# A change to a kernel

A Trainium2 kernel in Tile. Each change is traced through the code before it is run; then its result is given, and at the end why.

## The inputs

The reference program's inputs, by name, type and shape:

~~~text
L0_attn_x: float32 [16, 512, 128]
L0_attn_wave_w: float32 [16, 128]
L0_attn_wave_b: float32 [16]
L0_attn_kernel_w: float32 [512, 128]
L0_attn_kernel_b: float32 [512]
L0_attn_out_w: float32 [128, 128]
L0_ffn_w12: float32 [8, 512, 128]
L0_ffn_w3: float32 [8, 128, 256]
L0_ffn_gate_w: float32 [8, 128]
L0_c: float32 [16, 128]
L0_wmod: float32 [128, 768]
~~~

## The kernel

This version passes the check below. Parts that the changes do not touch are left out, as marked.

~~~python
from contextlib import ExitStack
import concourse.bass as bass
import concourse.tile as tile
from concourse import mybir
from concourse.masks import make_identity
from concourse._compat import with_exitstack
from concourse.ap import dram_disjoint_views
FP = mybir.dt.float32
BF = mybir.dt.bfloat16
F16 = mybir.dt.float16
I16 = mybir.dt.int16
I32 = mybir.dt.int32
U8 = mybir.dt.uint8
AF = mybir.ActivationFunctionType
ALU = mybir.AluOpType
AX = mybir.AxisListType
PSUM = bass.MemoryType.PSUM
B, L, C = 16, 512, 128
H, K = 8, 64
E, FF = 8, 256
P = 128
NT = L // P
BW = 8
NA = L // BW
NE = K + 1
NCOL = L + 2 * NE
FAR = 1.0e5
TIE = 2.0 ** -19
GRID = 32.0
LN_EPS = 1e-5
MIN_FREQ, MAX_FREQ = 1.0, 16.0
D = C // H
NQ = H // 2
GB = 4
NG = B // GB
NP = GB // 2
GR = GB * BW
PADB = 5
# ... lines 39 to 45 stand in the diff
@with_exitstack
def adaln_kernel(
    ctx: ExitStack,
    tc: tile.TileContext,
    x: bass.AP,
    wave_wT: bass.AP,
    wave_b: bass.AP,
    kernel_wT: bass.AP,
    kernel_b: bass.AP,
    out_wT: bass.AP,
    w12T: bass.AP,
    w3T: bass.AP,
    gate_wT: bass.AP,
    cT: bass.AP,
    wmod: bass.AP,
    pos: bass.AP,
    lower: bass.AP,
    out: bass.AP,
):
    nc = tc.nc
    V, S, G, T = nc.vector, nc.scalar, nc.gpsimd, nc.tensor
    def pool(name, bufs, **kw):
        return ctx.enter_context(tc.tile_pool(name=name, bufs=bufs, **kw))
    const = pool("const", 1)
    dram = pool("dram", 1, space=bass.MemoryType.DRAM)
    ps_v = pool("ps_v", 2, space=PSUM)
    ps_y = pool("ps_y", 1, space=PSUM)
    ps_m = pool("ps_m", 3, space=PSUM)
    big = pool("big", 1)
    attn_scope = ExitStack()
    work = attn_scope.enter_context(tc.tile_pool(name="work", bufs=2))
    setup_scope = ExitStack()
    setup = setup_scope.enter_context(tc.tile_pool(name="setup", bufs=1))
    def vtile(name):
        return ps_v.tile([P, 2, L], FP, tag="v", name=name)
    def mtile(name):
        return ps_m.tile([P, L], FP, tag="m", name=name)
    def load(name, src, shape, eng=None):
        t = const.tile(shape, FP, name=name)
        (eng or nc.sync).dma_start(t, src)
        return t
    xrows = x.rearrange("b (a r) d -> (b a) (r d)", r=BW)
    def load_x(p):
        t = work.tile([P, BW, C], FP, tag="xin", name="xin")
        nc.sync.dma_start(t, xrows[p * P : (p + 1) * P].rearrange("p (r d) -> p r d", r=BW))
        return t
    c_sb = load("c_sb", cT, [P, B])
    xins = [load_x(0), load_x(1)]
    wm_sb = setup.tile([P, 6 * C], FP, tag="wm", name="wm_sb")
# ... lines 95 to 97 left out
    ident = const.tile([P, P], FP, name="ident")
    make_identity(nc, ident)
    sc = const.tile([P, B], FP, name="sc")
    S.activation(sc, c_sb, AF.Sigmoid)
    V.tensor_tensor(sc, sc, c_sb, ALU.mult)
    gpt = vtile("gpt")
    gp = gpt.rearrange("p n t -> p (n t)")[0:B]
    T.matmul(gp[:, 0 : 4 * C], sc, wm_sb[:, 0 : 4 * C], start=True, stop=True)
    T.matmul(gp[:, 4 * C : 6 * C], sc, wm_sb[:, 4 * C : 6 * C], start=True, stop=True)
    modr = setup.tile([B, 6, C], FP, tag="modr", name="modr")
    S.copy(modr.rearrange("b m c -> b (m c)"), gp[:, 0 : 6 * C])
    mod_d = dram.tile([B, 6, C], FP, name="mod_d")
    gsg = setup.tile([B, C], FP, tag="gsg", name="gsg")
    V.tensor_scalar(modr[:, 1:5:3, :], modr[:, 1:5:3, :], 1.0, None, ALU.add)
    nc.sync.dma_start(mod_d[:, 0:2], modr[:, 0:2])
    for m in (2, 5):
# ... lines 114 to 116 left out
        S.activation(g, g, AF.Abs)
# ... lines 118 to 120 left out
    def rstd(rs, var, src):
        t = src.tile(list(rs.shape), FP, tag="t", name="t")
        ve = src.tile(list(rs.shape), FP, tag="ve", name="ve")
        ri, ti, vi = rs.bitcast(I32), t.bitcast(I32), ve.bitcast(I32)
        return [
            lambda: V.tensor_scalar(ve, var, LN_EPS, None, ALU.add),
            lambda: V.tensor_scalar(ti, vi, 1, None, ALU.arith_shift_right),
            lambda: V.tensor_scalar(ri, ti, -1.0, float(0x5F3759DF), ALU.mult, ALU.add),
# ... lines 129 to 140 left out
    def later(fn):
        if paced:
            late.append(fn)
# ... lines 144 to 149 left out
    class Group:
        def __init__(self, g):
            self.g, self.rws, self.zcs, self.turned = g, {}, {}, 0
        def begin(self):
            self.hT = big.tile([P, GB, NA, BW], FP, tag="hT", name="hT", bufs=2)
# ... lines 155 to 157 left out
            for p in range(NP):
                bc = work.tile([P, 2, C], FP, tag="bc1", name="bc")
                for n in range(2):
                    b = self.g * GB + 2 * p + n
                    nc.sync.dma_start(
                        bc[n * NA : (n + 1) * NA],
                        mod_d[b : b + 1, 0:2, :].to_broadcast([NA, 2, C]),
                    )
                self.bc.append(bc)
# ... lines 167 to 178 left out
        def scale(self, p, h):
            for r in (2 * h, 2 * h + 1):
                S.activation(
# ... lines 182 to 184 left out
        def modulate(self, p, h, k, eng=G):
            u = self.u[p][:, h * BW // 2 : (h + 1) * BW // 2]
            eng.tensor_tensor(
                u, u, self.bc[p][:, 1 - k : 2 - k, :].to_broadcast([P, BW // 2, C]),
                (ALU.mult, ALU.add)[k],
            )
        def store(self, p):
            u = self.u[p]
            z_d = zds[self.g, p] = dram.tile([2, NQ, L + BW, 2 * D], FP, name=f"z_d{self.g}_{p}")
            for n in range(2):
                ps = slice(n * NA, (n + 1) * NA)
# ... lines 196 to 203 left out
        def turn(self, p, h):
            hr = BW // 2
            tp = mtile("htp").rearrange("p (r b a) -> p r b a", r=hr, b=2)
            for k in range(hr):
                T.transpose(
                    tp[:, k].rearrange("p b a -> p (b a)"), self.u[p][:, h * hr + k, :], ident
                )
            later(lambda: self.turned_by(tp, p, h))
        def turned_by(self, tp, p, h):
            hr = BW // 2
            for n in range(2):
                S.copy(
                    self.hT[:, 2 * p + n, :, h * hr : (h + 1) * hr],
# ... lines 217 to 219 left out
        def pieces(self, eng=G):
# ... lines 221 to 237 left out
            out += [Work(lambda p=p, h=h: self.turn(p, h), pe=0.7, act=1.3, lag=1) for p, h in two]
            out += [Work(lambda p=p: self.store(p)) for p in range(NP)]
            return out
        def waves(self):
            wt = mtile("wt")
            for b in range(GB):
                T.matmul(
                    wt[32 * b : 32 * b + 32], wv_sb[:, b % 2, :],
                    self.hT[:, b].rearrange("p c r -> p (c r)"), start=True, stop=True,
                    skip_group_check=True,
                )
            self.wr = work.tile([P, L], FP, tag="ev", name="wr", bufs=3)
            later(lambda: S.activation(self.wr, wt, AF.Identity, bias=wvb_sb))
        def gates(self):
            tp = mtile("wtp").rearrange("p (i t) -> p i t", i=NT)
            for i in range(NT):
                T.transpose(tp[:, i, :], self.wr[:, i * P : (i + 1) * P], ident)
# ... lines 255 to 259 left out
            later(lambda: S.activation(self.tokens(self.f), tv[:, :, :, 0:H], AF.Sigmoid))
            later(lambda: S.activation(self.tokens(self.vl), tv[:, :, :, H : 2 * H], AF.Tanh))
# ... lines 262 to 283 left out
        def center(self, k):
            rfp, vcp = self.parts(R_RF, 4), self.parts(R_C, 4)
            if k == 0:
                rel = crel.unsqueeze(1).unsqueeze(3).to_broadcast([P, GB, NT, H])
# ... lines 288 to 293 left out
            if k == 1:
                rel = crel.unsqueeze(1).unsqueeze(3).to_broadcast([P, GB, NT, H])
# ... lines 296 to 307 left out
        def rows(self, b):
            tp = mtile("rtp").bitcast(BF)[:, 0:L].rearrange("p (i t) -> p i t", i=NT)
            for i in range(NT):
                T.transpose(tp[:, i, :], prm[:, b * NT + i].rearrange("p q r -> p (q r)"), idb)
            rw = self.rws[b] = work.tile([P, L], BF, tag="rw", name="rw", bufs=2 * GB)
            later(lambda: S.copy(rw, tp.rearrange("p i t -> p (i t)")))
        def ends(self, b, k):
            if k == 0:
                za = self.za = work.tile([P, 2, 2, 32], FP, tag="za", name="za")
                for s, (c, r) in enumerate(((0, 0), (NA - 1, BW - 1))):
                    V.tensor_scalar(za[:, s], hm[:, s], self.hT[:, b, c, r : r + 1], None, ALU.mult)
                zc = self.zcs[b] = work.tile([P, 2, P], FP, tag="zc", name="zc", bufs=2 * GB)
                G.memset(zc, 0.0)
                return
            zp, zc = mtile("zp")[:, 0:P], self.zcs[b]
            T.transpose(zp, self.za.rearrange("p s n k -> p (s n k)"), ident)
            for s in range(2):
                ps = slice(64 * s, 64 * s + 64)
                later(lambda ps=ps, s=s: S.copy(zc[ps, s, :], zp[ps]))
# ... lines 327 to 346 left out
    def kernel_values(gr, q, k):
        kd_ = kds[q % 2]
        kp = mtile("kp")
        T.matmul(
            kp, kw[:, q].rearrange("p k n -> p (k n)"),
            gr.hT[:, :, 16 * k : 16 * k + 16].rearrange("p b c r -> p c b r"), start=True, stop=True,
        )
        later(lambda: kernel_rows(kp, q, k))
    def kernel_rows(kp, q, k):
        kd_ = kds[q % 2]
        ev = work.tile([P, L], FP, tag="ev", name="ev", bufs=3)
        S.activation(ev, kp, AF.Identity, bias=kbc[:, q : q + 1])
        cols = slice(1 + 16 * k, 17 + 16 * k)
        nc.sync.dma_start(kd_[2 * PADB : KROWS - 2 * PADB, cols].rearrange("p c t -> p (c t)"), ev)
        for o, p0 in ((0, 0), (KROWS - 2 * PADB, P - 2)):
            nc.sync.dma_start(
                kd_[o : o + 2 * PADB, cols].rearrange("(k n) c t -> n k (c t)", n=2),
                ev[p0 : p0 + 2].unsqueeze(1).to_broadcast([2, PADB, L]),
            )
    def load_kernel(q, k):
# ... lines 367 to 370 left out
        row = 2 * (PADB + K // 2 + a0 - s1)
        src = bass.AP(
            kd_.tensor, kd_.offset + row * KW + s1 * GR,
# ... lines 374 to 379 left out
    kw = const.tile([P, NQ, K, 2], FP, name="kw")
    S.copy(
        kw.rearrange("p q k n -> p q n k"), kwr.rearrange("p (q n) k -> p q n k", n=2)
    )
    kbc = const.tile([P, NQ], FP, name="kbc")
# ... lines 385 to 388 left out
    zero = const.tile([P, 193], FP, name="zero")
    G.memset(zero, 0.0)
# ... lines 391 to 394 left out
    for kt in kts:
        G.memset(kt, 0.0)
# ... lines 397 to 406 left out
    idb = const.tile([P, P], BF, name="idb")
    V.tensor_copy(idb, ident)
    negn = const.tile([P, P], BF, name="negn")
    V.tensor_scalar(negn, ident, -SUB, None, ALU.mult)
    ones = const.tile([P, P], FP, name="ones")
    G.memset(ones, 1.0)
    wv_sb = const.tile([P, 2, 32], FP, name="wv_sb")
    wvb_sb = const.tile([P, 1], FP, name="wvb_sb")
    G.memset(wv_sb, 0.0)
    G.memset(wvb_sb, 0.0)
# ... lines 417 to 425 left out
    toki = const.tile([P, NT], I32, name="toki")
    G.iota(toki, pattern=[[P, NT]], base=0, channel_multiplier=1)
    tok = const.tile([P, NT], FP, name="tok")
    V.tensor_copy(tok, toki)
    crel = const.tile([P, NT], FP, name="crel")
    V.tensor_scalar(crel, tok, -1.0, float(L // 2), ALU.mult, ALU.add)
    gt_sb = load("gt_sb", gate_wT, [P, E])
    lower_sb = load("lower_sb", lower, [P, E * E])
    ow = const.tile([P, 2, C], FP, name="ow")
# ... lines 435 to 439 left out
    kd = const.tile([P, NQ, 2, 2, K // 2], FP, name="kd")
# ... lines 441 to 447 left out
    bd = const.tile([P, NQ], FP, name="bd")
    bnx = const.tile([P, NQ], FP, name="bnx")
    G.memset(bnx, 0.0)
# ... lines 451 to 460 left out
    par = const.tile([P, 1], FP, name="par")
# ... lines 462 to 464 left out
    npar = const.tile([P, 1], FP, name="npar")
    V.tensor_scalar(npar, par, -1.0, 1.0, ALU.mult, ALU.add)
    hsel = const.tile([P, 2, 2 * D], FP, name="hsel")
# ... lines 468 to 478 left out
    G.iota(pi, pattern=[[0, 1]], base=0, channel_multiplier=1)
# ... lines 480 to 482 left out
    for o in range(0, P, 32):
        V.tensor_scalar(s8[o : o + 32], pf[o : o + 32], float(-o), 8.0, ALU.add, ALU.mult)
# ... lines 485 to 488 left out
    for r in range(NV):
        V.tensor_scalar(jt[:, r : r + 1], a8, float(r - L // 2), None, ALU.add)
    t1 = setup.tile([P, NV + 3, NR], FP, tag="t5", name="t1")
    G.memset(t1, 0.0)
    for n in range(2):
        V.tensor_scalar(
            t1[:, 0:NV, R_RF + n : R_L : 4], jt.unsqueeze(2).to_broadcast([P, NV, 3]),
            odd[:, n : n + 1], None, ALU.mult,
        )
        V.tensor_copy(
            t1[:, 0:NV, R_C + n : R_L : 4],
            odd[:, n : n + 1].unsqueeze(2).to_broadcast([P, NV, 3]),
        )
    for k, val in enumerate((GRID, -GRID, -TIE)):
# ... lines 503 to 506 left out
    sg = setup.tile([P, 1], FP, tag="t7", name="sg")
    V.tensor_scalar(sg, msk, -1.0, 1.0, ALU.mult, ALU.add)
    V.tensor_scalar(sg[64:P], sg[64:P], -1.0, None, ALU.mult)
    ed = setup.tile([P, 1], FP, tag="t8", name="ed")
    V.tensor_scalar(ed[0:64], s8[0:64], 248.0, None, ALU.subtract)
    V.tensor_copy(ed[64:P], s8[64:P])
    V.tensor_tensor(ed, ed, sg, ALU.mult)
    for qd in range(4):
        ps, n, right = slice(32 * qd, 32 * qd + 32), qd % 2, qd >= 2
        V.tensor_copy(t1[ps, I_E, R_RF + n : R_L : 4], ed[ps].to_broadcast([32, 3]))
        V.tensor_copy(t1[ps, I_E, R_L + n : R_ONE : 2], sg[ps].to_broadcast([32, 3]))
        V.memset(t1[ps, I_0, R_RF + n : R_L : 4], -float(L // 2))
        V.memset(t1[ps, I_0, R_C + n : R_L : 4], -1.0 if right else 1.0)
        vals = (-GRID, GRID + 32.0, TIE) if right else (GRID, -GRID, -TIE)
        for k, val in enumerate(vals):
            V.memset(t1[ps, I_E : I_0 + 1, R_ONE + k : R_ONE + k + 1], val)
    nm = setup.tile([P, 1], FP, tag="t9", name="nm")
    V.tensor_scalar(nm, msk, -1.0, 1.0, ALU.mult, ALU.add)
    V.tensor_scalar(t1[:, I_E, R_ONE : R_ONE + 3], t1[:, I_E, R_ONE : R_ONE + 3], nm, None, ALU.mult)
    V.tensor_scalar(msk, msk, 64.0, None, ALU.mult)
    V.tensor_tensor(t1[:, I_E, R_ONE : R_ONE + 1], t1[:, I_E, R_ONE : R_ONE + 1], msk, ALU.add)
    V.memset(t1[0:64, I_F, R_ONE : R_ONE + 1], 1.0)
    for n, m in ((0, npar), (1, par)):
        fr = t1[64:P, I_F, R_F + n : R_F + 6 : 2]
        V.tensor_scalar(fr, ones[64:P, 0:3], m[64:P], -1.0, ALU.mult, ALU.mult)
    t4 = setup.tile([P, NV + 3, NQ, NR], BF, tag="t10", name="t4")
    V.tensor_copy(t4, t1.unsqueeze(2).to_broadcast([P, NV + 3, NQ, NR]))
    vt = const.tile([P, NV + 3, P], BF, name="vt")
    for o in range(0, NV + 3, 4):
        tp = mtile("tp").bitcast(BF)[:, 0 : 4 * P].rearrange("p (i t) -> p i t", i=4)
        for i in range(4):
            T.transpose(tp[:, i, :], t4[:, o + i].rearrange("p q r -> p (q r)"), idb)
        S.copy(vt[:, o : o + 4, :], tp)
    hm = const.tile([P, 2, 2, 32], FP, name="hm")
    for n, m in ((0, npar), (1, par)):
        for s in range(2):
            V.tensor_scalar(hm[:, s, n, :], ones[:, 0:32], m, None, ALU.mult)
    prm = const.tile([P, GB * NT, NQ, NR], BF, name="prm")
    G.memset(prm, 0.0)
    V.memset(prm[:, :, :, R_ONE : R_ONE + 3], 1.0)
    for f in first.taps():
        f.fn()
    for k in range(4):
        kernel_values(first, 1, k)
    setup_scope.close()
    cell = attn_scope.enter_context(tc.tile_pool(name="cell", bufs=2))
    lo_t = dram.tile([E * REG, 2 + C], FP, name="lo_d")
# ... lines 554 to 567 stand in the diff
        return [lambda e=e: piece(e) for e in range(E)]
    tri = const.tile([P, P], BF, name="tri")
    G.memset(tri, 1.0)
    G.affine_select(tri, tri, pattern=[[1, P]], compare_op=ALU.is_gt, fill=0.0, base=0, channel_multiplier=-1)
    oneb = const.tile([P, P], BF, name="oneb")
    G.memset(oneb, 1.0)
    regi = const.tile([P, 2, E], I32, name="regi")
    G.iota(regi, pattern=[[0, 2], [REG, E]], base=0, channel_multiplier=0)
    reg0 = const.tile([P, 2, E], FP, name="reg0")
    V.tensor_copy(reg0, regi)
    run = const.tile([P, 2, E], FP, name="run")
    V.tensor_copy(run, reg0)
    def counting(name, n, step, base):
        t = const.tile([P, n], I32, name=name + "i")
        G.iota(t, pattern=[[step, n]], base=base, channel_multiplier=0)
        f = const.tile([P, n], FP, name=name)
        V.tensor_copy(f, t)
        return f
    xm5 = counting("xm5", E, 1, 2 - (E - 1))
# ... lines 587 to 593 stand in the diff
        zi = cell.tile([P, BW + 1, 2 * D], FP, tag="zi", name="zi", bufs=4)
        src = zds[g, b // 2][b % 2, q]
        for n in range(2):
            zn = zi[n:P:2]
            nc.sync.dma_start(zn[:, 0:BW, :], src[0:L].rearrange("(a r) d -> a r d", r=BW))
            nc.sync.dma_start(
                zn[:, BW : BW + 1, :],
                src[BW : L + BW].rearrange("(a r) d -> a r d", r=BW)[:, 0:1, :],
            )
        return zi
    def mask_z(zi):
        dz = cell.tile([P, BW, 2 * D], FP, tag="dz", name="dz", bufs=4)
        return [
            lambda: G.tensor_tensor(zi, zi, hsel[:, 0:1, :].to_broadcast([P, BW + 1, 2 * D]), ALU.mult),
            lambda: G.tensor_tensor(dz, zi[:, 1 : BW + 1], zi[:, 0:BW], ALU.subtract),
        ], (zi[:, 1 : BW + 1], dz)
    ENDS = ((0, 0), (1, NA - CL))
    class Cells:
        def __init__(self, gr, q, p):
            self.gr, self.q, self.p = gr, q, p
            self.clip = [None, None]
        def load(self):
            self.zi = [load_z(self.gr.g, self.q, 2 * self.p + n) for n in range(2)]
        def mask(self, k):
            if k == 0:
                made = [mask_z(zi) for zi in self.zi]
                self.zt = [m[1] for m in made]
                self.masks = [f for m in made for f in m[0]]
            self.masks[k]()
        def begin(self):
            self.rw = [self.gr.rws[2 * self.p + n] for n in range(2)]
            self.prev, self.ready = None, []
        def row_group(self, n):
            o = 32 * ((self.q + 2 * n) % NQ)
            return slice(o, o + 32)
        def values(self, j):
            v = self.v = vtile("v")
            for n in range(2):
                g = self.row_group(n)
                T.matmul(v[:, n, :], vt[g, j, :], self.rw[n][g], start=True, stop=True)
            self.new = None
            if j < BW:
                n8 = cell.tile([P, 2, L], U8, tag="n8", name="n8", bufs=3)
                S.activation(n8, v, AF.Relu)
                self.new = cell.tile([P, 2, L], I16, tag="nk", name="nk", bufs=3)
                G.tensor_scalar(self.new, n8, 64.0, 64.0, ALU.mult, ALU.add)
        def kernel(self, j):
            kt = kts[self.q % 2]
            if j == 0:
                self.kc = cell.tile([P, 2, L], FP, tag="kc", name="kc", bufs=1)
# ... lines 644 to 647 left out
            src = bass.AP(
# ... lines 649 to 651 left out
            S.copy(self.kc.rearrange("p n (c r) -> p n c r", r=BW)[:, :, :, r0 : r0 + nr], src)
        def subtract(self, j):
            prev, self.prev = self.prev, self.new
            if j:
                for n in range(2):
                    T.matmul(
                        self.v[:, n, :], negn, prev[:, n, :].bitcast(F16), start=False, stop=True,
                        skip_group_check=True,
                    )
        def taps(self, j):
# ... lines 662 to 664 left out
            w = cell.tile([P, 2, L], FP, tag="w", name="w")
            V.scalar_tensor_tensor(w, v, -0.5, self.kc, ALU.is_gt, ALU.mult)
            xx = cell.tile([P, 2, L], FP, tag="xx", name="xx")
            V.scalar_tensor_tensor(xx, v, TIE + 0.5, w, ALU.add, ALU.mult)
            self.ready.append((r, w, xx))
        def contract(self):
            r, w, xx = self.ready.pop(0)
            if r == 0:
                self.y = ps_y.tile([P, L], FP, tag="y", name="y")
            for k, m in ((1, xx), (0, w)):
                for n in range(2):
                    o = 64 * k + 32 * n
                    T.matmul(
                        self.y[o : o + 32], self.zt[n][k][:, r, :], m[:, n, :], start=(r == 0),
                        stop=(r == BW - 1), skip_group_check=True,
                    )
        def clip_count(self, n):
# ... lines 682 to 684 left out
            for t, i in ((ce, I_E), (ck, I_0)):
                for s, c0 in ENDS:
                    ps = slice(64 * s, 64 * s + 64)
                    T.matmul(
# ... lines 689 to 691 left out
            for s, c0 in ENDS:
                T.matmul(
                    kc[64 * s : 64 * s + 64], kd[:, q, s].rearrange("p n k -> p (n k)"),
                    self.gr.hT[:, b, c0 : c0 + CL].rearrange("p c r -> p (c r)"), start=True, stop=True,
                )
            later(lambda: self.clip_out(n, ce, ck, kc))
        def clip_out(self, n, ce, ck, kc):
            q, N = self.q, CL * BW
            cn = cell.tile([P, 2, N], I32, tag="cn", name="cn")
            S.activation(cn[:, 0], ce, AF.Relu)
            S.activation(cn[:, 1], ck, AF.Relu)
            kb = cell.tile([P, N], FP, tag="kb", name="kb", bufs=1)
            S.activation(kb, kc, AF.Identity, bias=bd[:, q : q + 1])
            self.clip[n] = (cn, kb)
        def clip_weight(self, n):
            cn, kb = self.clip[n]
            ct = cell.tile([P, CL * BW], FP, tag="ct", name="ct", bufs=1)
            V.scalar_tensor_tensor(ct, cn[:, 0], 32.0, cn[:, 1], ALU.min, ALU.min)
            wc = cell.tile([P, CL * BW], FP, tag="wc", name="wc")
            V.tensor_tensor(wc, kb, ct, ALU.mult)
            self.clip[n] = wc
        def clip_add(self):
            for s, c0 in ENDS:
                for n in range(2):
                    zc = self.gr.zcs[2 * self.p + n]
                    T.matmul(
                        self.y[32 * n : 32 * n + 32, BW * c0 : BW * (c0 + CL)],
                        zc[:, s, self.q * 2 * D : (self.q + 1) * 2 * D],
                        self.clip[n], start=False, stop=False, skip_group_check=True,
                    )
        def take(self):
            ys = self.ys = cell.tile([P, L], FP, tag="ys", name="ys", bufs=1)
            S.copy(ys, self.y)
        def finish(self, eng=G):
            fp = mtile("fp")
            for n in range(2):
                g = self.row_group(n)
                for o in (32 * n, 64 + 32 * n):
                    T.matmul(
                        fp[o : o + 32], vt[g, I_F, o : o + 32], self.rw[n][g], start=True, stop=True,
                        skip_group_check=True,
                    )
            later(lambda: self.times(fp, eng))
        def times(self, fp, eng):
            fs = cell.tile([P, L], FP, tag="fs", name="fs", bufs=1)
            S.copy(fs, fp)
            yg = self.yg = cell.tile([P, L], FP, tag="yg", name="yg", bufs=2)
            eng.tensor_tensor(yg, self.ys, fs, ALU.mult)
        def keep(self):
            self.y_d = dram.tile([P, L], FP, name=f"y_d{self.gr.g}_{self.q}_{self.p}")
            nc.sync.dma_start(self.y_d, self.yg)
    P_LO, S_HI, H2, X1, GB2, P_HI, TOK = 0, 1, 2, 2 + C, 2 + 2 * C, 2 + 3 * C, 3 + 3 * C
    WROW = 4 + 3 * C
    class Dispatch:
        def __init__(self, gr, cs):
            self.cs = cs
            self.b0 = gr.g * GB + 2 * cs[0].p
            self.po = [None, None]
        def begin(self):
            self.w = [work.tile([P, NT, WROW], FP, tag="wrow", name="wrow", bufs=4) for _ in range(2)]
            self.gb = work.tile([P, 2, C], FP, tag="gb", name="gb", bufs=1)
            self.yl, self.xt = [], []
            for n in range(2):
                b = self.b0 + n
                t = work.tile([P, NT, C], FP, tag="xt", name="xt", bufs=2)
                nc.sync.dma_start(t, x[b].rearrange("(i p) d -> p i d", p=P))
                self.xt.append(t)
                nc.sync.dma_start(self.gb[:, n, :], mod_d[b : b + 1, 2, :].to_broadcast([P, C]))
                nc.sync.dma_start(
                    self.w[n][:, :, GB2:P_HI], mod_d[b : b + 1, 5:6, :].to_broadcast([P, NT, C])
                )
                self.yl.append([cell.tile([P, L], FP, tag="yl", name="yl", bufs=4) for _ in range(2)])
                for q in range(NQ - 1):
                    self.rows_of(n, q, self.cs[q].y_d)
        def rows_of(self, n, q, src):
            for k in range(2):
                o, i = 64 * (q % 2) + 32 * k, 64 * k + 32 * n
                nc.sync.dma_start(self.yl[n][q // 2][o : o + 32], src[i : i + 32])
        def load_last(self):
            for n in range(2):
                self.rows_of(n, NQ - 1, self.cs[-1].yg)
# ... lines 773 to 776 left out
        def load_shift(self):
            self.bc = []
            for m in range(2):
                b = self.b0 + m
                bc = work.tile([P, 2, C], FP, tag="bc", name="bc2")
                nc.sync.dma_start(bc, mod_d[b : b + 1, 3:5, :].to_broadcast([P, 2, C]))
                self.bc.append(bc)
        def multiply(self, n, k):
            po = mtile("po")[:, 0 : 2 * C].rearrange("p (i d) -> p i d", i=2)
            for i in range(2):
                for h in range(2):
                    o = (2 * k + i) * P
                    T.matmul(
                        po[:, i], self.yl[n][h][:, o : o + P], ow[:, h, :],
                        start=(h == 0), stop=(h == 1), skip_group_check=True,
                    )
            x1 = self.w[n][:, 2 * k : 2 * k + 2, X1:GB2]
            later(
                lambda: V.tensor_tensor(
                    x1, po, self.gb[:, n : n + 1, :].to_broadcast([P, 2, C]), ALU.mult
                )
            )
        def add(self, n, eng=G):
# ... lines 800 to 815 left out
        def scale(self, n, both=False):
            w = self.w[n]
            for i in range(NT):
# ... lines 819 to 825 left out
                S.activation(
# ... lines 827 to 829 left out
        def modulate(self, n, k, eng=G):
            h2, bc = self.w[n][:, :, H2:X1], self.bc[n]
            eng.tensor_tensor(
                h2, h2, bc[:, 1 - k : 2 - k, :].to_broadcast([P, NT, C]), (ALU.mult, ALU.add)[k]
            )
        def transpose(self, n):
            if n == 0:
                self.hT = work.tile([P, 2, L], FP, tag="h2T", name="h2T", bufs=1)
            tp = mtile("ntp").rearrange("p (i t) -> p i t", i=NT)
            for i in range(NT):
                T.transpose(tp[:, i, :], self.w[n][:, i, H2:X1], ident)
            later(lambda: S.copy(self.hT[:, n, :], tp.rearrange("p i t -> p (i t)")))
        def scores(self):
            sp = mtile("sp")[:, 0 : 2 * NT * E].rearrange("p (i e) -> p i e", e=E)
            for k in range(2 * NT):
                n, i = divmod(k, NT)
                T.matmul(
                    sp[:, k, :], self.hT[:, n, i * P : (i + 1) * P], gt_sb, start=True, stop=True
                )
            self.s = work.tile([P, 2 * NT, E], FP, tag="s", name="s", bufs=1)
            later(lambda: S.copy(self.s, sp))
        def ranks(self, k):
# ... lines 852 to 854 left out
            if k == 0:
                ge = cell.tile([P, n2 * E * E], FP, tag="ge", name="ge", bufs=1)
                ge = self.ge = ge.rearrange("p (i e f) -> p i e f", i=n2, e=E)
                V.tensor_tensor(
                    ge, s.unsqueeze(2).to_broadcast(full), s.unsqueeze(3).to_broadcast(full), ALU.is_ge
                )
            elif k == 1:
                low = lower_sb.rearrange("p (e f) -> p e f", e=E).unsqueeze(1).to_broadcast(full)
                V.tensor_tensor(self.ge, self.ge, low, ALU.mult)
            elif k == 2:
                row = self.row = work.tile([P, n2, E], FP, tag="row", name="rowsum", bufs=1)
                V.tensor_reduce(row, self.ge, AX.X, ALU.add)
# ... lines 867 to 869 left out
        def pick(self):
            n2, row, col = 2 * NT, self.row, self.col
            full = [P, n2, E]
            V.tensor_tensor(row, row, col, ALU.subtract)
            top = self.top = work.tile(full, FP, tag="top", name="top", bufs=1)
            V.tensor_tensor(top, row, xm5.unsqueeze(1).to_broadcast(full), ALU.is_lt)
            V.tensor_tensor(col, top, k8.unsqueeze(1).to_broadcast(full), ALU.mult)
# ... lines 877 to 881 left out
        def shares(self):
# ... lines 883 to 886 left out
            V.tensor_tensor(ms, oh, self.s.unsqueeze(2).to_broadcast([P, n2, 2, E]), ALU.mult)
# ... lines 888 to 891 left out
            for n in range(2):
                df, w = self.df[:, n * NT : (n + 1) * NT], self.w[n]
                S.activation(w[:, :, P_LO : P_LO + 1], df, AF.Sigmoid)
                S.activation(w[:, :, P_HI : P_HI + 1], df, AF.Sigmoid, scale=-1.0)
        def count(self):
            ob, k2 = self.ob, 2 * E
            rk = mtile("rk")
            for n in range(2):
                o = n * (NT + 1) * k2
                for i in range(NT):
                    for k in range(i + 1):
                        T.matmul(
                            rk[:, o + i * k2 : o + i * k2 + k2], tri if k == i else oneb,
                            ob[:, n * NT + k, :], start=(k == 0), stop=(k == i),
                            skip_group_check=True,
                        )
                for k in range(NT):
                    T.matmul(
                        rk[:, o + NT * k2 : o + NT * k2 + k2], oneb, ob[:, n * NT + k, :],
                        start=(k == 0), stop=(k == NT - 1), skip_group_check=True,
# ... lines 912 to 914 left out
            later(lambda: S.copy(self.rk, rk[:, 0:m]))
        def places(self, k):
            k2 = 2 * E
            sl, rf = self.ms, run.rearrange("p s e -> p (s e)")
            if k < 2:
                o = k * (NT + 1) * k2
                V.tensor_tensor(
                    sl[:, k * NT : (k + 1) * NT].rearrange("p i s e -> p i (s e)"),
                    self.rk[:, o : o + NT * k2].rearrange("p (i k) -> p i k", k=k2),
                    rf.unsqueeze(1).to_broadcast([P, NT, k2]), ALU.add,
                )
                V.tensor_tensor(rf, rf, self.rk[:, o + NT * k2 : o + NT * k2 + k2], ALU.add)
            elif k == 2:
                V.tensor_tensor(sl, sl, self.oh, ALU.mult)
                pl = self.pl = work.tile([P, 2 * NT, 2], FP, tag="pl", name="pl", bufs=1)
                V.tensor_reduce(pl, sl, AX.X, ALU.add)
                self.at = big.tile([P, 2, 2 * NT], I32, tag="at", name="at", bufs=2)
                V.tensor_copy(self.at.rearrange("p s i -> p i s"), pl)
            else:
                for n in range(2):
                    w = self.w[n]
                    V.tensor_scalar(
                        w[:, :, S_HI : S_HI + 1], self.pl[:, n * NT : (n + 1) * NT, 1:2],
                        -float(SKIP), None, ALU.add,
                    )
                    V.tensor_scalar(
                        w[:, :, TOK : TOK + 1], tok.unsqueeze(2), 1.0,
                        float((self.b0 + n) * L - SKIP), ALU.mult, ALU.add,
                    )
        def put(self, k, s):
            name, o, m = (("lo", P_LO, 2 + C), ("hi", H2, 3 * C + 2))[s]
            n, i = divmod(k, NT)
            G.indirect_dma_start(
                views[name][self.b0 * NT + k],
                bass.IndirectOffsetOnAxis(ap=self.at[:, s, k : k + 1], axis=0),
                self.w[n][:, i, o : o + m], None,
            )
        def make(self, last=False):
            e = V if last else G
# ... lines 954 to 956 left out
            out = [
                Work(lambda n=n, k=k: self.multiply(n, k), 6 * int(n == k == 0), pe=0.8, dve=0.4)
                for n in range(2) for k in range(2)
            ]
            out += [Work(lambda: self.add(0, e), 1, pool=1.1), Work(lambda: self.add(1, e), pool=1.1)]
            out += [
                Work(lambda n=n, h=h: self.moments(n, h), int(n == h == 0), dve=0.9)
                for n in range(2) for h in range(2)
            ]
            out += [Work(lambda: root.extend(self.root()))]
            out += [Work(lambda: [root.pop(0)() for _ in range(4)], dve=0.9) for _ in range(3)]
            out += [Work(self.shift, dve=0.2)]
            out += two(lambda n: self.scale(n, last), 1, act=1.2)
            for k in range(2):
                out += two(lambda n, k=k: self.modulate(n, k, e), 1 - k, pool=1.1)
            return out
        def sort(self):
            out = [Work(lambda n=n: self.transpose(n), 1 - n, pe=0.7, act=0.6) for n in range(2)]
            out += [Work(self.scores, 1, pe=1.0, act=0.2)]
            out += [
                Work(lambda k=k: self.ranks(k), int(k == 0), dve=(0.7, 0.7, 0.7, 1.0)[k]) for k in range(4)
            ]
            out += [Work(self.pick, dve=1.1), Work(self.shares, dve=1.0, act=0.8)]
            out += [Work(self.count, 1, pe=1.2, act=0.3)]
            out += [
                Work(lambda k=k: self.places(k), int(k == 0), dve=(0.5, 0.5, 0.9, 0.8)[k]) for k in range(4)
            ]
            return out
        def puts(self):
            return [
                Work(lambda k=k, s=s: self.put(k, s), int(k == s == 0), pool=1.3)
                for s in range(2) for k in range(2 * NT)
            ]
    wx = {}
    def load_w12():
        t = kts[0].rearrange("p s n t -> p (s n t)")
        wx[0] = t[:, 0 : E * 2 * FF].rearrange("p (e f) -> p e f", e=E)
        nc.sync.dma_start(wx[0], w12T)
    def load_w3():
        t = big.tile([P, GB, NA, BW], FP, tag="hT", name="w3_sb", bufs=2)
        wx[1] = t.rearrange("p b c r -> p (b c r)").rearrange("p (e f) -> p e f", e=E)
        nc.sync.dma_start(wx[1], w3T.rearrange("p e n c -> p e (n c)"))
    tab = const.tile([P, 2, 2, NTL], I32, name="tab")
    sk = const.tile([P, 2, NTL], FP, name="sk")
    def tile_table():
        def small(name, shape, dt=FP):
# ... lines 1003 to 1009 stand in the diff
            ) if n > 64 else t
        cnt = small("cnt", [P, 2, E])
# ... lines 1012 to 1018 stand in the diff
        low = lower_sb.rearrange("p (e f) -> p e f", e=E).unsqueeze(1).to_broadcast([P, 2, E, E])
        V.tensor_tensor(sq, tl.unsqueeze(2).to_broadcast([P, 2, E, E]), low, ALU.mult)
        upto = small("upto", [P, 2, E])
        V.tensor_reduce(upto, sq, AX.X, ALU.add)
        V.tensor_tensor(upto, upto, tl, ALU.add)
        dc = small("dc", [P, 2, E - 1])
        V.tensor_tensor(dc, cnt[:, :, 1:E], cnt[:, :, 0 : E - 1], ALU.subtract)
        full = [P, 2, NTL, E - 1]
        past = small("past", full)
        V.tensor_tensor(
            past, upto[:, :, 0 : E - 1].unsqueeze(2).to_broadcast(full),
            kf.unsqueeze(1).unsqueeze(3).to_broadcast(full), ALU.is_le,
        )
        ef = small("ef", [P, 2, NTL])
        V.tensor_reduce(ef, past, AX.X, ALU.add)
        pm = small("pm", full)
        V.tensor_tensor(pm, past, tl[:, :, 0 : E - 1].unsqueeze(2).to_broadcast(full), ALU.mult)
        V.tensor_reduce(sk, pm, AX.X, ALU.add)
        V.tensor_tensor(sk, kf.unsqueeze(1).to_broadcast([P, 2, NTL]), sk, ALU.subtract)
        V.tensor_scalar(sk, sk, float(MT), None, ALU.mult)
        V.tensor_tensor(pm, past, dc.unsqueeze(2).to_broadcast(full), ALU.mult)
        bs = small("bs", [P, 2, NTL])
        V.tensor_reduce(bs, pm, AX.X, ALU.add)
        V.tensor_tensor(bs, bs, cnt[:, :, 0:1].to_broadcast([P, 2, NTL]), ALU.add)
        V.tensor_scalar(bs, bs, -float(MT), 0.0, ALU.add, ALU.max)
        V.tensor_tensor(bs, bs, sk, ALU.min)
        V.tensor_tensor(sk, sk, bs, ALU.subtract)
        V.scalar_tensor_tensor(bs, ef, float(REG), bs, ALU.mult, ALU.add)
        V.tensor_copy(tab[:, :, 0, :], bs)
        V.tensor_copy(tab[:, :, 1, :], ef)
    filling = fill(lo_t, 2 + C) + fill(hi_t, 3 * C + 2) + fill(yh_t, C)
    ET = mybir.EngineType
    IN_ORDER = {ET.PE, ET.Activation, ET.DVE, ET.Pool, ET.SP}
    NS = BW + 1
    groups = [first] + [Group(g) for g in range(1, NG)]
    order = [(g, q, p) for g in range(NG) for q in range(NQ) for p in range(NP)]
    order[-3], order[-2] = order[-2], order[-3]
    ENDING = NG * NQ - 2
    cs = [Cells(groups[g], q, p) for g, q, p in order]
    by = dict(zip(order, cs))
    PER = NQ * NP * NS
    total = len(cs) * NS
    class Line:
        def __init__(self):
            self.items, self.last = [], -9
        def step(self, s, room):
# ... lines 1065 to 1078 left out
    room = dict(bank=0, pe=0.0, dve=0.0, act=0.0, pool=0.0)
    begun, put_out = [], []
    last = Dispatch(groups[-1], [by[NG - 1, q, NP - 1] for q in range(NQ)])
    def rows_job(g, p, ahead=False):
        d = Dispatch(groups[g], [by[g, q, p] for q in range(NQ)])
        def begin():
# ... lines 1085 to 1090 left out
            begun.append(d)
# ... lines 1092 to 1096 left out
        def sort():
            sorting.items += d.sort() + [Work(lambda: (putting.items.extend(d.puts()), put_out.append(d)))]
# ... lines 1099 to 1104 left out
    def between(s):
# ... lines 1106 to 1110 left out
        for e, k in dict(pe=1.2, dve=1.0 if i else 3.2, act=1.8 if i else 1.3, pool=2.1).items():
# ... lines 1112 to 1159 left out
            elif i == 4:
                begun[-1].load_last()
                making.last = s - 4
        if u == len(cs) - 1:
            if i == 2:
                load_w12()
                load_w3()
            elif i == 6:
                last.begin()
                last.load_shift()
            room.update(pe=2.0, dve=2.0, act=3.0, pool=4.0)
        lines = (putting, preparing, sorting, making) if g < NG - 1 else (sorting, making, putting)
        for line in lines:
            line.step(s, room)
        if s % PER == PER - 1:
            preparing.drain()
    with tc.manual_schedule(engines=IN_ORDER):
        paced.append(True)
        cs[0].load()
        for k in range(4):
            cs[0].mask(k)
        for s in range(total + 2):
            u, i = divmod(s, NS)
            if s < total:
                if i == 0:
                    cs[u].begin()
                cs[u].values(i)
            if s >= 2 and (s - 2) % NS:
                cs[(s - 2) // NS].contract()
            if s < total:
                cs[u].subtract(i)
                cs[u].kernel(i)
                flush()
                between(s)
                cs[u].taps(i)
        flush()
        paced.clear()
        cs[-1].take()
        cs[-1].finish(V)
        making.drain()
        sorting.drain()
        last.load_last()
        putting.drain()
        for w in last.make(True) + last.sort():
            w.fn()
        for w in last.puts():
            w.fn()
# ... lines 1207 to 1255 stand in the diff
        ph, k, row, po = (t[n] for n in ("ph", "k", "row", "po"))
        c0, c1 = ((P_LO, S_HI), (P_HI - H2, TOK - H2))[ph]
        full = [P, NT, C]
# ... lines 1259 to 1267 stand in the diff
        )
        if ph:
            V.tensor_tensor(o, o, t["yl"], ALU.add)
            V.tensor_tensor(o, o, row[:, :, GB2 - H2 : P_HI - H2], ALU.mult)
            V.tensor_tensor(o, o, row[:, :, X1 - H2 : GB2 - H2], ALU.add)
        for i in range(NT):
            dst = out_v[k * NT + i].rearrange("b l d -> (b l) d") if ph else views["yh"][k * NT + i]
            G.indirect_dma_start(
# ... lines 1276 to 1297 stand in the diff
    p = np.arange(P)
    pos = np.zeros((P, NT, NCOL), np.float32)
    jp = np.arange(L)
    j = BW * (jp % NA) + jp // NA
    edge = BW * np.arange(NE) - BW * K // 2
    for i in range(NT):
        tok = (BW * (p % NA) + 2 * i + p // NA)[:, None]
        pos[:, i, :L] = j[None, :] - tok
        left = np.minimum(edge[None, :], -tok)
        left[:, K] = -tok[:, 0]
        right = np.maximum(edge[None, :], L - 1 - tok)
        right[:, 0] = L - 1 - tok[:, 0]
        pos[:, i, L : L + NE] = left
        pos[:, i, L] = -FAR
        pos[:, i, L + NE :] = right
        pos[:, i, NCOL - 1] = FAR
    lower = (np.arange(E)[None, :] < np.arange(E)[:, None]).astype(np.float32)
    return pos, np.ascontiguousarray(np.broadcast_to(lower.reshape(1, -1), (P, E * E)))
def kernel(
    L0_attn_x, L0_attn_wave_w, L0_attn_wave_b, L0_attn_kernel_w, L0_attn_kernel_b,
    L0_attn_out_w, L0_ffn_w12, L0_ffn_w3, L0_ffn_gate_w, L0_c, L0_wmod,
):
    import numpy as np
    import concourse.bacc as bacc
    from concourse.bass_utils import run_bass_kernel_spmd
    pos, lower = _tables()
    arrays = {
        "x": L0_attn_x,
        "wave_wT": np.asarray(L0_attn_wave_w).reshape(H, 2, C).transpose(2, 1, 0).reshape(C, 2 * H),
        "wave_b": np.asarray(L0_attn_wave_b).reshape(H, 2).T.reshape(2 * H),
        "kernel_wT": np.asarray(L0_attn_kernel_w).T,
        "kernel_b": L0_attn_kernel_b,
        "out_wT": np.asarray(L0_attn_out_w).T,
        "w12T": np.asarray(L0_ffn_w12).transpose(2, 0, 1),
        "w3T": np.asarray(L0_ffn_w3).reshape(E, C, FF // P, P).transpose(3, 0, 2, 1),
        "gate_wT": np.asarray(L0_ffn_gate_w).T,
        "cT": np.asarray(L0_c).T,
        "wmod": L0_wmod,
        "pos": pos,
        "lower": lower,
    }
    arrays = {f"in_{k}": np.ascontiguousarray(v) for k, v in arrays.items()}
    nc = bacc.Bacc("TRN2", target_bir_lowering=False, num_devices=1)
    args = [
        nc.dram_tensor(k, v.shape, mybir.dt.from_np(v.dtype), kind="ExternalInput").ap()
        for k, v in arrays.items()
    ]
    args.append(nc.dram_tensor("out_0", (B, L, C), FP, kind="ExternalOutput").ap())
# ... lines 1346 to 1349 left out
~~~

## The check

Each version is built for the chip and then run in the instruction-level simulator with its race detector on. The run must end, and the outputs must be finite and agree with the reference within bounds. A version can fail by a data race, a semaphore race, a deadlock, NaN or inf, wrong values, a read of memory that it has not written, or a refusal by the build. The simulator fills memory that was never written with NaN and refuses most reads of bytes that still belong to an earlier tile. Tile gives a tile its slot at its first write; tiles of one tag take their slots in the order in which the code first writes them, while other ready work may be reordered; a deadlock over slots is found when the kernel is built. The race detector takes semaphore waits and drains, with what follows from them, as order. Queue order serves between TensorE's matmuls and transposes, except in the row-tile case below; on another engine it does not order a compute instruction's write after an earlier compute instruction's read, whatever the distance. It also counts as data races, when nothing orders them, two engines on one PSUM bank and 32-partition quadrant, reads included; two matmuls from different row tiles of one tiling mode into one bank and quadrant; and two Pool instructions in which different Q7 cores both read or both write the same 16 partitions, the cores being counted from each operand's start partition. A wait on an engine's compute instruction covers its earlier compute instructions. Most reads of SBUF or PSUM bytes last written under another tensor's name are refused, padding included.

## Change 1, to the kernel above

~~~diff
--- before.py
+++ after.py
@@ -39,7 +39,9 @@
 NSLOT = NA + 1
 CL = 33
 REG = B * L
-MT = 512
+MT = 256
+MI = MT // P
+TW = 2
 NTL = B * L // MT + E - 2
 SKIP = 2 * E * REG
 SUB = 2.0 ** 18
@@ -554,14 +556,14 @@
     hi_t = dram.tile([E * REG, 3 * C + 2], FP, name="hi_d")
     yh_t = dram.tile([E * REG, C], FP, name="yh_d")
     views = {}
-    for name, t, n in (("lo", lo_t, B * NT), ("hi", hi_t, B * NT), ("yh", yh_t, NTL * NT)):
+    for name, t, n in (("lo", lo_t, B * NT), ("hi", hi_t, B * NT), ("yh", yh_t, NTL * MI)):
         views[name] = dram_disjoint_views(t, n)
     def fill(t, width):
         m = MT * width // P
         w = next(d for d in range(193, 0, -1) if m % d == 0)
         def piece(e):
             nc.sync.dma_start(
-                t[e * REG : e * REG + MT, :].rearrange("(p i) w -> p (i w)", i=NT).rearrange(
+                t[e * REG : e * REG + MT, :].rearrange("(p i) w -> p (i w)", i=MI).rearrange(
                     "p (j k) -> p j k", k=w),
                 zero[:, 0:w].unsqueeze(1).to_broadcast([P, m // w, w]),
             )
@@ -587,7 +589,7 @@
     k8 = counting("k8", E, -1, E)
     kf = counting("kf", NTL, 1, 0)
     rpi = const.tile([P, NT], I32, name="rpi")
-    G.iota(rpi, pattern=[[1, NT]], base=0, channel_multiplier=NT)
+    G.iota(rpi, pattern=[[0, TW], [1, MI]], base=0, channel_multiplier=MI)
     rp = const.tile([P, NT], FP, name="rp")
     V.tensor_copy(rp, rpi)
     def load_z(g, q, b):
@@ -1003,7 +1005,7 @@
             n = 1
             for k in shape[1:]:
                 n *= k
-            t = cell.tile([P, L], dt, tag="yg", name=name) if n > 64 else const.tile(shape, dt, name=name)
+            t = cell.tile([P, 2 * L], dt, tag="w", name=name) if n > 64 else const.tile(shape, dt, name=name)
             return t[:, 0:n].rearrange(
                 *{3: ("p (a b) -> p a b",), 4: ("p (a b c) -> p a b c",)}[len(shape)],
                 **dict(zip("abc", shape[1:-1])),
@@ -1012,7 +1014,7 @@
         V.tensor_tensor(cnt, run, reg0, ALU.subtract)
         tli = small("tli", [P, 2, E], I32)
         V.tensor_scalar(tli, cnt, float(MT - 1), None, ALU.add)
-        V.tensor_scalar(tli, tli, 9, None, ALU.arith_shift_right)
+        V.tensor_scalar(tli, tli, 8, None, ALU.arith_shift_right)
         tl = small("tl", [P, 2, E])
         V.tensor_copy(tl, tli)
         sq = small("sq", [P, 2, E, E])
@@ -1207,49 +1209,65 @@
         tile_table()
     attn_scope.close()
     moe = pool("moe", 2)
-    out_v = dram_disjoint_views(out, NTL * NT)
+    out_v = dram_disjoint_views(out, NTL * MI)
     def front(ph, k):
         width = (2 + C, 3 * C + 2)[ph]
-        at = nc.sync.value_load(tab[0:1, ph, 0, k : k + 1], min_val=0, max_val=E * REG - MT)
-        row = moe.tile([P, NT, width], FP, tag=f"row{ph}", name=f"row{ph}", bufs=(4, 6)[ph])
-        nc.sync.dma_start(
-            row, (lo_t, hi_t)[ph][bass.ds(at, MT), :].rearrange("(p i) w -> p i w", i=NT)
-        )
-        yl = None
+        t = dict(ph=ph, k=k, yl=None, wc=[])
+        row = t["row"] = moe.tile([P, NT, width], FP, tag=f"row{ph}", name=f"row{ph}", bufs=(4, 6)[ph])
         if ph:
-            yl = moe.tile([P, NT, C], FP, tag="yl", name="yl2", bufs=3)
-            nc.sync.dma_start(yl, yh_t[bass.ds(at, MT), :].rearrange("(p i) w -> p i w", i=NT))
-        e = S.value_load(tab[0:1, ph, 1, k : k + 1], min_val=0, max_val=E - 1)
-        wc = moe.tile([P, 2 * FF + FF // P * C], FP, tag="wcp", name="wcp", bufs=3)
-        S.copy(wc[:, 0 : 2 * FF], wx[0][:, bass.ds(e, 1), :].rearrange("p o f -> p (o f)"))
-        S.copy(wc[:, 2 * FF :], wx[1][:, bass.ds(e, 1), :].rearrange("p o f -> p (o f)"))
-        return dict(ph=ph, k=k, row=row, yl=yl, wc=wc)
+            t["yl"] = moe.tile([P, NT, C], FP, tag="yl", name="yl2", bufs=3)
+        for n in range(TW):
+            at = nc.sync.value_load(
+                tab[0:1, ph, 0, TW * k + n : TW * k + n + 1], min_val=0, max_val=E * REG - MT
+            )
+            here = slice(MI * n, MI * n + MI)
+            nc.sync.dma_start(
+                row[:, here], (lo_t, hi_t)[ph][bass.ds(at, MT), :].rearrange("(p i) w -> p i w", i=MI)
+            )
+            if ph:
+                nc.sync.dma_start(
+                    t["yl"][:, here], yh_t[bass.ds(at, MT), :].rearrange("(p i) w -> p i w", i=MI)
+                )
+        return t
+    def weights(t):
+        for n in range(TW):
+            k = TW * t["k"] + n
+            e = S.value_load(tab[0:1, t["ph"], 1, k : k + 1], min_val=0, max_val=E - 1)
+            wc = moe.tile([P, 2 * FF + FF // P * C], FP, tag="wcp", name="wcp", bufs=3 * TW)
+            S.copy(wc[:, 0 : 2 * FF], wx[0][:, bass.ds(e, 1), :].rearrange("p o f -> p (o f)"))
+            S.copy(wc[:, 2 * FF :], wx[1][:, bass.ds(e, 1), :].rearrange("p o f -> p (o f)"))
+            t["wc"].append(wc)
     def turn(t):
         o = H2 if t["ph"] == 0 else 0
         tp = mtile("ntp").rearrange("p (i t) -> p i t", i=NT)
         for i in range(NT):
             T.transpose(tp[:, i, :], t["row"][:, i, o : o + C], ident)
-        t["hT"] = moe.tile([P, MT], FP, tag="h2", name="h2")
+        t["hT"] = moe.tile([P, NT * P], FP, tag="h2", name="h2")
         S.copy(t["hT"], tp.rearrange("p i t -> p (i t)"))
     def hidden(t, n):
-        wc, hT = t["wc"], t["hT"]
+        hT = t["hT"]
         if n == 0:
-            t["hid"] = moe.tile([P, 2, MT], FP, tag="hid", name="hid")
+            t["hid"] = moe.tile([P, 2, NT * P], FP, tag="hid", name="hid")
         hp = vtile("hp")
         for m in range(2):
             o = m * FF + n * P
-            T.matmul(hp[:, m, :], wc[:, o : o + P], hT, start=True, stop=True)
-        sl = moe.tile([P, MT], FP, tag="fs", name="sl")
+            for w in range(TW):
+                here = slice(MT * w, MT * w + MT)
+                T.matmul(
+                    hp[:, m, here], t["wc"][w][:, o : o + P], hT[:, here], start=True, stop=True,
+                    skip_group_check=True,
+                )
+        sl = moe.tile([P, NT * P], FP, tag="fs", name="sl")
         S.activation(sl, hp[:, 0, :], AF.Silu)
         V.tensor_tensor(t["hid"][:, n, :], sl, hp[:, 1, :], ALU.mult)
     def output(t):
-        wc, hid = t["wc"], t["hid"]
+        hid = t["hid"]
         po = t["po"] = mtile("po").rearrange("p (i d) -> p i d", i=NT)
         for i in range(NT):
             for n in range(FF // P):
                 o = 2 * FF + n * C
                 T.matmul(
-                    po[:, i, :], hid[:, n, i * P : (i + 1) * P], wc[:, o : o + C],
+                    po[:, i, :], hid[:, n, i * P : (i + 1) * P], t["wc"][i // MI][:, o : o + C],
                     start=(n == 0), stop=(n == FF // P - 1),
                 )
     def put_out(t):
@@ -1259,9 +1277,12 @@
         o = moe.tile(full, FP, tag="o", name="o", bufs=3)
         V.tensor_tensor(o, po, row[:, :, c0 : c0 + 1].to_broadcast(full), ALU.mult)
         sk_ = moe.tile([P, NT, 1], FP, tag="skp", name="skp")
-        V.tensor_scalar(
-            sk_, rp.unsqueeze(2), sk[:, ph, k : k + 1], float(SKIP), ALU.is_lt, ALU.mult
-        )
+        for n in range(TW):
+            here = slice(MI * n, MI * n + MI)
+            V.tensor_scalar(
+                sk_[:, here], rp[:, here].unsqueeze(2), sk[:, ph, TW * k + n : TW * k + n + 1],
+                float(SKIP), ALU.is_lt, ALU.mult,
+            )
         at = moe.tile([P, NT, 1], I32, tag="to", name="to", bufs=4)
         V.scalar_tensor_tensor(
             at, row[:, :, c1 : c1 + 1], float(SKIP), sk_, ALU.add, ALU.add
@@ -1276,22 +1297,25 @@
                 dst, bass.IndirectOffsetOnAxis(ap=at[:, i, :], axis=0), o[:, i, :], None,
                 bounds_check=(E * REG - 1, B * L - 1)[ph], oob_is_err=False,
             )
-    tiles = [(ph, k) for ph in range(2) for k in range(NTL)]
+    tiles = [(ph, k) for ph in range(2) for k in range(NTL // TW)]
     with tc.manual_schedule(engines={ET.PE, ET.Activation, ET.DVE, ET.Pool}):
         cur, old = front(*tiles[0]), None
+        weights(cur)
         turn(cur)
         for n in range(len(tiles) + 1):
             nxt = front(*tiles[n + 1]) if n + 1 < len(tiles) else None
             if cur:
                 hidden(cur, 0)
+            if nxt:
+                turn(nxt)
             if old:
                 output(old)
             if cur:
                 hidden(cur, 1)
+            if nxt:
+                weights(nxt)
             if old:
                 put_out(old)
-            if nxt:
-                turn(nxt)
             cur, old = nxt, cur
 def _tables():
     import numpy as np
~~~

### Trace

1. The hunks in order.
- Constants: MT 512→256, MI=2, TW=2, so NTL = 4096/256 + 6 = 22 (was 14).
- `views`: yh gets NTL*MI = 44 views. `fill` zeroes 256 rows per expert, with i=MI.
- `rpi`: iota pattern `[[0, TW], [1, MI]]`, multiplier 2.
- `small`: large temporaries move from tag `yg` to tag `w`, [P, 1024].
- `tli` shift 9→8.
- `front`: two windows per tile, each with its own `at` and DMAs. `weights` is split out, and `wcp` bufs go 3→6.
- `hidden`: four matmuls per call, 256 columns each. `output` picks `t["wc"][i // MI]`. `put_out` makes `sk_` in two pieces.
- Loop: 11 supertiles per phase; `turn(nxt)` moves before `output(old)`, and `weights(nxt)` comes after `hidden(cur, 1)`.

2. Is 22 enough? A slot holds 4096 rows over at most seven experts, since the low pick is never expert 7 and the high pick is never 0. The sum of ceil(c/256) is at most floor((4096 + 7*255)/256) = 22. It is even, so `range(NTL // TW)` covers tab indices 0..21. `views["yh"][k * NT + i]` peaks at 10*4+3 = 43 of 44, and `out_v` likewise.

3. Table arithmetic. `(cnt + 255) >> 8` is the ceiling. For cnt=300 there are two tiles. Tile 0 has sk=0, base 0, skip 0. Tile 1 has sk=256, base min(44, 256)=44, skip 212, so rows 44..255 are not stored twice. A dummy tile has sk=512, base 44, skip 468, which exceeds every row number. The highest base is 7*4096+3840 = 32512 = `E * REG - MT`.

4. Are unfilled rows read now that the fill is halved? With cnt ≥ 256 the base is at most cnt-256, so only rows below cnt are read. With cnt < 256 the base is 0 and rows 0..255 are read, exactly those filled. A low-phase dummy goes to expert 7 with cnt 0 and skip 0. Its rows are zero, so `at` = 0 + SKIP = 65536, past `bounds_check` and dropped. The fill divides: lo 2*130=260, w=130; hi 2*386=772, w=193 (four pieces); yh 256, w=128. `zero` has 193 columns.

5. Row numbering. The DMA view "(p i) w" with i=2 puts row 2p+i at [p, i]. The iota gives 2p+i for each window: partition 5 holds 10, 11, 10, 11. Does a two-dimensional pattern on a [P, 4] output stand? The element count matches (2*2=4), the output is contiguous, and a zero step is used already in `regi`. There, though, the output has the pattern's dims. The printed lines show no rule requiring that; the Trainium skill does not say. A small build risk stays.

6. `small` in tag `w`. Tiles above 64 elements: `sq` 128, `past` 2*22*7=308, `pm` 308; `ef` and `bs` have 44 and go to const. A `w` slot is 4096 bytes, the same as [P, 2, L], with two slots. `sq` is last read by the `upto` reduce, before `pm` is first written, so at most `past` and `pm` live together. The earlier `w` tiles are read by `contract`, whose last call is in the s loop, ahead of `tile_table()` on PE. Each temporary is written over its whole used range before it is read.

7. PSUM in `hidden`. hp[:, m, 0:256] and hp[:, m, 256:512] share a bank, both start=True. Does the second erase the first? The Trainium skill's PSUM page says the flag clears the written-bits over the bank, not the data, and neither half accumulates later, so the data stay. Both come from full-row matmuls, so there is no row-tile conflict. ACT and DVE read after Tile's waits. `output` keeps its groups sequential: i=0 runs n=0,1, then i=1.

8. Data mapping. `turn` puts row[:, i] in hT columns i*128.., so window w is columns 256w..256w+255. `hidden` uses wc[w] there, and `output` uses wc[i // 2] for i=0..3. `sk[:, ph, TW*k+n]` matches window n.

9. Slots over the loop. First trip: weights(0) and turn(0) run before the loop, so hidden(0,0) has two wc entries. Middle trip n=5: `weights(6)` takes the two `wcp` slots of tile 4 or 3. Six slots hold tiles 4, 5, 6, and tile 3's last read was output(3) in trip 4. h2 (2 slots): turn(6) takes the slot of tile 4, last read by hidden(4,1) in trip 4. hid (2): hidden(5,0) takes tile 3's, read in trip 4. `ps_m` has three: ntp is drained by the adjacent S.copy, po by put_out. Last trip: `nxt` and `cur` are None and only output and put_out run.

10. Could the earlier `turn(nxt)` close a cycle at the phase change? In trip 10, front(hi 0) reads yh; that needs put_outs emitted before it, up to low tile 8, done in trip 9. turn(hi 0) on PE waits for its `row` DMAs, and output(9) comes after it. Nothing in the DMA's waits depends on output(9). In trip 11 the same holds with put_out(9) in trip 10. No cycle.

11. That read precedes put_outs 9 and 10 in code. Does it need their rows? High windows 0,1 need low experts below their own. A high window 1 of expert 2 needs low experts 0 and 1, at most 17 tiles, all within tiles 0..17. For windows 2,3 up to expert 4: low experts 0..3, at most 19 tiles, below 20. Balanced routing puts experts 5 and 6 in the last low tiles. The data are there, and the late writes go to other rows.

12. Space. `wcp` grows 9216 bytes to 18432; moe totals about row0 8320 + row1 37056 + yl 6144 + wcp 18432 + h2 4096 + hid 8192 + fs 4096 + o 6144, near 92.5 KB. It opens after `attn_scope.close()` frees `work` and `cell`, whose printed tiles sum to more (wrow alone is 24.8 KB, w and xx 16 KB). Const grows by a few hundred bytes. Full totals cannot be formed.

13. Registers: value_loads go from 28 to 44 on each of SP and ACT. ACT is kept in order, so each value is used at once by the two copies. SP is outside the manual list and could load several ahead; allocation is automatic, and the limit is not stated.

14. Operands: `rp[:, here].unsqueeze(2)` and `sk_[:, here]` are [P, 2, 1] with a [P, 1] scalar on VectorE, legal. Both pieces of `sk_` are written before the combined read.

15. Forecast: no fault follows from the printed lines. The riskiest new access is the pair of `yh_t` reads in the first high-phase fronts ahead of the last low stores; the count bound in step 11 closes it. The remaining doubt is the build: the iota shape and SP registers. A pass is expected.

Verdict before the run: it passes the check (chance of passing: 80 in 100).

### Result

The version deadlocked.

~~~text
DeadlockException: Deadlock detected!
Tile pm_11194 (needed by I-11195, InstTensorTensor from kernel.py::1037) is waiting for a slot of tag 'w' of pool 'cell' (bufs=2); all of that tag's slots are held by ef_11192, past_11190.
If the tiles on a line above must be live at the same time, raise bufs= for their tag or give some of them another tag.
  line 1370, in kernel: with tile.TileContext(nc) as tc:
~~~

## Trying a fix

The message says that `pm` waits for a slot of tag `w` in pool `cell`, whose two slots are held by `past` and `ef`. With B = 16 and L = 512, B * L is 8192, so `MT = 256` makes NTL 32 + 6 = 38, not the 22 of step 2. `ef` and `bs` therefore have 76 elements, exceed the 64 in `small` and leave `const` for `cell`. `past` is read again by the two products into `pm`, and `ef` by the closing `scalar_tensor_tensor`, so three tiles must live in two slots. `MT = 256` together with `tag="w"` set this off. A repair needs a place for `ef` and `bs` outside `w`. Tag `yg`, which `small` used before, has one without new space; `past` and `pm`, 532 elements each, must keep the wider slots.

~~~diff
--- before.py
+++ after.py
@@ -1006,5 +1006,8 @@
             for k in shape[1:]:
                 n *= k
-            t = cell.tile([P, 2 * L], dt, tag="w", name=name) if n > 64 else const.tile(shape, dt, name=name)
+            wide = n > L
+            t = cell.tile(
+                [P, 2 * L if wide else L], dt, tag="w" if wide else "yg", name=name
+            ) if n > 64 else const.tile(shape, dt, name=name)
             return t[:, 0:n].rearrange(
                 *{3: ("p (a b) -> p a b",), 4: ("p (a b c) -> p a b c",)}[len(shape)],
~~~

`w` then serves only `past` and `pm`, two tiles for two slots. `yg` serves `sq`, `ef` and `bs`: `bs` takes the slot of `sq`, whose last read, the reduce into `upto`, precedes it, while `ef` stays in the other. Neither tag's slot grows, so no space is added. Left over are faults the deadlock may have hidden: the space total, registers on SP, and the early `yh_t` reads with 19 supertiles per phase. Chance of passing: 80 in 100.

The patched version was refused by the build.

~~~text
NotImplementedError: out of registers and spilling not implemented
Failure during register allocation:
No available registers for SP_tmp_14223
Allocatable registers: 54
  Neighbor SP_tmp_14221 is using register Some(61)
  Neighbor SP_tmp_load_tab_678_11737 is using register Some(15)
  Neighbor SP_tmp_load_tab_678_12600 is using register Some(32)
  Neighbor SP_tmp_load_tab_678_13303 is using register Some(45)
  Neighbor SP_tmp_load_tab_678_14116 is using register Some(13)
  Neighbor SP_tmp_load_tab_678_12222 is using register Some(25)
  Neighbor SP_tmp_load_tab_678_14013 is using register Some(58)
  Neighbor SP_tmp_load_tab_678_13089 is using register Some(42)
  Neighbor SP_tmp_load_tab_678_11921 is using register Some(18)
  ... and 44 more neighbors
Computing register values again before their reads did not free enough registers.
[cut]
~~~

### A second try, on top of the first

The run shows the first fault gone: the build now gets past the slots and stops at another fault that it hid, registers. The message, cut at its end, finds none of 54 allocatable registers for `SP_tmp_14223`; its printed neighbors are mostly `SP_tmp_load_tab` values, so many `at` loads are live together. `front` now makes TW = 2 loads for each of 19 supertiles in two phases, 76, where 22 tiles in two phases made 44. The last `manual_schedule` leaves out `ET.SP`. The loads need only `tab`, while their DMAs wait for slots of `row`, so the loads likely run ahead. The loop `for n in range(TW)` in `front` set it off. A repair can keep each load beside its DMAs; `IN_ORDER`, which the attention part uses, adds SP.

~~~diff
--- before.py
+++ after.py
@@ -1302,5 +1302,5 @@
             )
     tiles = [(ph, k) for ph in range(2) for k in range(NTL // TW)]
-    with tc.manual_schedule(engines={ET.PE, ET.Activation, ET.DVE, ET.Pool}):
+    with tc.manual_schedule(engines=IN_ORDER):
         cur, old = front(*tiles[0]), None
         weights(cur)
~~~

With SP in code order, each `at` is used by its one or two DMAs before the next load, so few registers stay live. Every slot that `front` waits for is freed by a `put_out` of an earlier trip: four slots for `row0`, six for `row1`, three for `yl`, so the order closes no cycle. Left are the registers on ACT, which also makes 76 loads but was already in order, and whatever the run itself may show. Chance of passing: 80 in 100.

The patched version passed the check.

The run confirms both patches together, not either alone; the patched version was not run on a chip. The last patch cures the register fault and gives up SP loads running ahead. Four readings need correcting: "`w` then serves only" omits `taps`; `tag="w"` was not needed, since `yg` also has two slots; without "`for n in range(TW)`", `MT = 256` still makes 76 loads. Also, `bs` did not have to leave `w`: `past` is read for the last time before `bs` is first written, so moving `ef` alone would have left two live tiles for the two slots.

## Why change 1 failed

A tile keeps its slot until its last access, read or write, and an input of the instruction that first writes another tile counts as live. The rule follows from the first message and the order of the code. Before the change 2·22 = 44 kept `ef` and `bs` in `const`.

The second rule: a loaded value holds its register until its last use, so loads free to run ahead of their DMAs add up. Before, all 44 loads fitted in 54 registers.

On a chip. The build stops while the instructions are being ordered, so no program exists and nothing reaches a chip.

The trace in hindsight. Step 6 went wrong: "`ef` and `bs` have 44 and go to const". Its lifetime argument was right in form, but it counted only `past` and `pm` as live, and their 308 elements should be 532. The root is step 1, which took `B * L` as 4096 and so `NTL` as 22 "(was 14)". The printed `B, L = 16, 512` shows the move to `cell` before any run, so step 15's "no fault follows from the printed lines" is false as well.

The same slip runs on. Step 2 should be floor((8192 + 1785)/256) = 38, 19 supertiles per phase and a top view index of 75 of 76. Step 3's highest base is 65280. Step 4's `SKIP` is 131072, and its "skip 0" holds only for the first low-phase dummy: the next ones have 256, 512 and so on, and their rows are dropped all the same.

Step 13 named the second fault, SP loading ahead, but its "28 to 44 on each of SP and ACT" should be 44 to 76. The smaller count left the doubt looking slight, and step 15 carried it on only as a remaining doubt.

Steps 10 and 11 place the phase change in trip 10; it is trip 18, when the last two low supertiles are not yet stored. Step 11's bound also assumes that the first high windows belong to low-numbered experts, which skewed routing need not give. The patched version passed the check, but no run tried such routing on purpose.

To carry over. When a tile-size constant changes, recompute every derived shape and count from the printed constants and test each against size thresholds that choose a pool or tag. Then count the tiles of each tag that are live at every first write, counting inputs of the writing instruction as live. Count the loaded values that are live together on every engine: in code order where it is kept, and with the loads free to run ahead where it is not.
